# A change to a kernel

A Trainium2 kernel in raw Bass. Each change is traced through the code before it is run; then its result is given, and at the end why.

## The inputs

The reference program's inputs, by name, type and shape:

~~~text
x: float32 [16, 128, 256]
ctx_512: float32 [16, 128, 64]
L0_attn_Wk: float32 [256, 256]
L0_attn_bk: float32 [256]
L0_attn_Wv: float32 [256, 256]
L0_attn_bv: float32 [256]
L0_attn_Wr: float32 [256, 256]
L0_attn_br: float32 [256]
L0_attn_Wo: float32 [256, 256]
L0_attn_bo: float32 [256]
L0_attn_tmk: float32 [1, 1, 256]
L0_attn_tmv: float32 [1, 1, 256]
L0_attn_tmr: float32 [1, 1, 256]
L0_attn_time_decay: float32 [256]
L0_attn_time_first: float32 [256]
L0_ffn_rn_pre1: float32 [256]
L0_ffn_rn_pre2: float32 [256]
L0_ffn_rn_post1: float32 [256]
L0_ffn_rn_post2: float32 [256]
L0_ffn_rn_post: float32 [256]
L0_ffn_w_gate: float32 [256, 1024]
L0_ffn_w_up: float32 [256, 1024]
L0_ffn_w_down: float32 [1024, 256]
L0_ffn_router_w: float32 [256, 8]
L0_ffn_router_scale: float32 [256]
L0_ffn_per_expert_scale: float32 [8]
L0_ffn_we_gate: float32 [8, 256, 128]
L0_ffn_we_up: float32 [8, 256, 128]
L0_ffn_we_down: float32 [8, 128, 256]
L1_attn_Wq: float32 [2048, 256]
L1_attn_Wk: float32 [512, 256]
L1_attn_Wv: float32 [512, 256]
L1_attn_Wo: float32 [256, 2048]
L1_attn_qn_w: float32 [128]
L1_attn_kn_w: float32 [128]
L1_xattn_Wq: float32 [256, 256]
L1_xattn_Wkv_expand: float32 [512, 64]
L1_xattn_Wout: float32 [256, 256]
L1_ffn_w_gate: float32 [1024, 256]
L1_ffn_w_up: float32 [1024, 256]
L1_ffn_w_down: float32 [256, 1024]
~~~

## The kernel

This version passes the check below. Parts that the changes do not touch are left out, as marked.

~~~python
from contextlib import ExitStack
import numpy as np
import concourse.bass as bass
from concourse import mybir
ALU = mybir.AluOpType
ACT = mybir.ActivationFunctionType
AX = mybir.AxisListType
F32 = mybir.dt.float32
BF16 = mybir.dt.bfloat16
F32R = mybir.dt.float32r
P = 128
NB = 16
D = 256
KC = D // P
GB = 4
NG = NB // GB
# ... lines 17 to 23 left out
Q_HEADS, KV_HEADS, HD = 32, 8, 8
# ... lines 25 to 52 left out
def need(engine, sem, count):
    if not isinstance(count, int) or count > 0:
        engine.wait_ge(sem, count)
class Own:
# ... lines 57 to 62 left out
    def wait(self, n=None):
        self.engine.wait_ge(self.sem, self.n if n is None else n)
    def again(self):
        self.wait()
        self.engine.sem_clear(self.sem)
        self.n = 0
# ... lines 69 to 72 left out
def rounds(engine, one):
    one(0, True, False)
    with engine.Fori(1, NG - 1) as g:
        one(g, False, False)
    one(NG - 1, False, True)
def load(nc, net):
# ... lines 79 to 88 left out
    for g in range(1, NG):
# ... lines 90 to 118 left out
def aggregate(dve, net, done):
    for b in range(NB):
        dve.bn_aggr(net.mean_var[:, b, :], net.stats[:, b, :]).then_inc(done, 1)
def inverse_root(pool, own, out, value, scratch, scale, eps, half):
    own.wait(own.did(pool.tensor_scalar(scratch, value, scale, eps, ALU.mult, ALU.add)))
    return pool.tensor_tensor(out, scratch, half, ALU.pow)
def scale_of(pool, own, net, scratch, aggregated, ready, first, end):
    of = slice(first, end)
    pool.wait_ge(aggregated, end)
    inverse_root(pool, own, net.rstd[:, of], net.mean_var[:, of, 1], scratch[:, of], 1.0, LN_EPS,
                 net.half[:, of]).then_inc(ready, 1)
def layer_norm_scale(pool, own, net, scratch, aggregated, ready, head):
    for first, end in ((0, head), (head, NB)):
        scale_of(pool, own, net, scratch, aggregated, ready, first, end)
def rwkv(nc, net, sem):
    with ExitStack() as ctx:
# ... lines 135 to 145 left out
        e1, e2, e2v = sb("rw_e1", row_tile), sb("rw_e2", row_tile), sb("rw_e2v", row_tile)
        num, den, rw = sb("rw_num", dense), sb("rw_den", dense), sb("rw_out", dense)
        neg_br, exp_decay = sb("rw_neg_br", [P, KC]), sb("rw_exp_decay", [P, KC])
        neg_decay, keep = sb("rw_neg_decay", [P, KC]), sb("rw_keep", [P, 3 * KC])
        scratch, shift = sb("rw_scratch", [P, NB]), sb("rw_shift", [P, NB])
        ps = ctx.enter_context(nc.psum_tensor("rw_psum", [P, 8, BANK], F32))
# ... lines 152 to 154 left out
        aggregated = sem("rw_aggregated")
        rstd_ready = sem("rw_rstd")
        shift_ready = sem("rw_shift_ready")
# ... lines 158 to 161 left out
        lowered = sem("rw_lowered")
        projected = sem("rw_projected")
        taken = sem("rw_taken")
        z_ready, capped = sem("rw_z_ready"), sem("rw_capped")
        weight = sem("rw_weight")
        e2v_ready = sem("rw_e2v_ready")
        v_read, er_read = sem("rw_v_read"), sem("rw_er_read")
        rw_ready = sem("rw_ready")
        out_ready = sem("rw_out_ready")
        added = sem("rw_added")
        own_dve, own_pool, own_act = sem("rw_own_dve"), sem("rw_own_pool"), sem("rw_own_act")
# ... lines 173 to 180 left out
        def tokens(tile, back=0, c=None):
            rows = tile[:, 0:KC * GB * ROW].rearrange("p (g w) -> p g w", w=ROW)[:, :, 1 - back:ROW - back]
            return rows if c is None else rows[:, GB * c:GB * c + GB, :]
        def chunk(tile, c, at=0):
            return tile[:, CHUNK * c + at:CHUNK * c + at + CHUNK]
        def before(name, c=None):
            return tokens(state[name], 0, c)
        def pads(tile):
            return tile[:, 0:KC * GB * ROW].rearrange("p (g w) -> p g w", w=ROW)[:, :, 0:1]
        def by_row(tile, c=None):
            rows = tile[:].rearrange("p c (j t) -> p (c j) t", t=P)
# ... lines 192 to 197 stand in the diff
        def _(pool):
            own = Own(pool, own_pool)
            pool.memset(decay[:], 0.0).then_inc(preset, 1)
            for tile, value in ((h_high.bitcast(F32), 0.0), (h_low.bitcast(F32), 0.0), (k, FAR),
                                (e1, 0.0), (e2, 0.0), (e2v, 0.0)):
                pool.memset(pads(tile), value).then_inc(preset, 1)
            own.did(pool.memset(net.half[:], -0.5))
# ... lines 205 to 219 stand in the diff
                pe.wait_ge(normed, g + 1)
                need(pe, added, GB * (g - 2))
                need(pe, lowered, KC * g)
                for c in range(KC):
                    for j in range(GB):
                        mm = pe.transpose(ps[:, c, j * P:j * P + P], h_tok[:, j, c * P:c * P + P], ident)
                mm.then_inc(turned, 1)
            def project(g, m):
                first = isinstance(g, int) and g == 0
                for oc in range(KC):
                    need(pe, taken, 3 * KC * (g - 1) + KC * m + oc + 1)
                    bank = ps[:, 2 + 2 * m + oc, :].rearrange("p (j t) -> p j t", t=P)
                    pe.wait_ge(padded, KC * (g + 1))
                    for step, (w, h) in enumerate(((w_high, h_high), (w_low, h_high), (w_high, h_low))):
                        if first:
                            pe.wait_ge((w_rounded, w_split, w_split)[step], 2 * KC * (m + 1))
                        if step == 2:
                            pe.wait_ge(lowered, KC * (g + 1))
                        for now in range(2):
                            for c in range(KC):
                                mm = pe.matmul(bank, w[:, m, now, c, oc * P:oc * P + P], tokens(h, 1 - now, c),
# ... lines 241 to 259 stand in the diff
            ident = net.const[:, CONST["ident"]]
            pe.wait_ge(net.in_const, 16)
            pe.wait_ge(preset, 8)
            def one(g, first, last):
                if not last:
                    turn(g + 1)
                    project(g + 1, 0)
                if first:
# ... lines 268 to 285 stand in the diff
            own = Own(act, own_act)
            def round_w(m):
                act.wait_ge(net.in_rwkv[m], 16)
                for now in range(2):
                    for c in range(KC):
                        factor = col(TMK + 2 * m, c) if now else keep[:, KC * m + c:KC * m + c + 1]
                        act.activation(w_high[:, m, now, c, :], net.rwkv_w[:, m, c, :], ACT.Copy,
                                       scale=factor).then_inc(w_rounded, 1)
            def normalise(g):
                need(act, turned, g)
                for j in range(GB):
                    b = GB * g + j
                    h = act.activation(h_tok[:, j, :], net.x[:, b, :], ACT.Identity,
                                       bias=shift[:, bass.ds(b, 1)], scale=net.rstd[:, bass.ds(b, 1)])
                h.then_inc(normed, 1)
            def pad_h(g):
                act.wait_ge(turned, g + 1)
                need(act, projected, 3 * KC * g)
                for c in range(KC):
                    act.activation(tokens(h_high, 0, c), ps[:, c, :].rearrange("p (j t) -> p j t", t=P),
                                   ACT.Copy).then_inc(padded, 1)
            def take(g, m):
                tile, func, bias, scale, read, times = (
                    (k, ACT.Identity, lambda c: col(BK, c), 1.0, z_ready, KC),
                    (v, ACT.Identity, lambda c: col(BV, c), 1.0, v_read, 1),
                    (er, ACT.Exp, lambda c: neg_br[:, c:c + 1], -1.0, er_read, 1))[m]
                need(act, read, times * g)
                for c in range(KC):
                    act.wait_ge(projected, 3 * KC * g + KC * m + c + 1)
                    act.activation(tokens(tile, 0, c),
                                   ps[:, 2 + 2 * m + c, :].rearrange("p (j t) -> p j t", t=P),
                                   func, bias=bias(c), scale=scale).then_inc(taken, 1)
            def weigh(g):
                for c in range(KC):
                    act.wait_ge(z_ready, KC * g + c + 1)
                    own.did(act.activation(tokens(e2, 0, c), by_row(z, c), ACT.Relu,
                                           bias=neg_decay[:, c:c + 1], scale=-1.0))
                for c in range(KC):
                    own.did(act.activation(tokens(e1, 0, c), by_row(z, c), ACT.Relu, bias=exp_decay[:, c:c + 1]))
                own.wait(own.n - KC)
                act.activation(tokens(e2), tokens(e2), ACT.Exp, scale=-1.0).then_inc(weight, 1)
                own.wait()
                act.activation(tokens(e1), tokens(e1), ACT.Exp, scale=-1.0).then_inc(weight, 1)
                act.wait_ge(capped, KC * (g + 1))
                act.activation(rho[:], rho[:], ACT.Exp).then_inc(weight, 1)
            act.wait_ge(net.in_fvec, 16)
            act.activation(exp_decay[:], net.fvec[:, DECAY:DECAY + KC], ACT.Exp).then_inc(decay_exp, 1)
            act.wait_ge(constants, 2)
            round_w(0)
            act.wait_ge(shift_ready, 1)
            normalise(0)
            act.wait_ge(preset, 8)
            pad_h(0)
# ... lines 339 to 357 stand in the diff
                act.activation(kbd.rearrange("p u j t -> p (u j t)"), zero, ACT.Copy, scale=0.0).then_inc(net.zeroed, 1)
        @block.vector
        def _(dve):
            own = Own(dve, own_dve)
            def scan(g):
                for c in range(KC):
                    dve.wait_ge(taken, 3 * KC * g + c + 1)
                    own.did(dve.tensor_tensor_scan(chunk(state["pp"], c, 1), chunk(decay, c), chunk(k, c), FAR,
                                                   ALU.add, ALU.max))
                for c in range(KC):
                    own.wait(own.n - KC + 1 + c)
                    dve.tensor_tensor(by_row(z, c), tokens(k, 0, c), before("pp", c),
                                      ALU.subtract).then_inc(z_ready, 1)
                for c in range(KC):
                    dve.wait_ge(z_ready, KC * g + c + 1)
                    dve.tensor_scalar(rho[:, c, :], z[:, c, :], col(FIRST, c), CAP,
                                      ALU.add, ALU.min).then_inc(capped, 1)
            def lower(g):
                for c in range(KC):
                    dve.wait_ge(padded, KC * g + c + 1)
                    need(dve, projected, 3 * KC * g)
                    dve.tensor_tensor(tokens(h_low, 0, c), ps[:, c, :].rearrange("p (j t) -> p j t", t=P),
                                      tokens(h_high, 0, c).bitcast(F32), ALU.subtract).then_inc(lowered, 1)
            def divide(g):
                dve.wait_ge(er_read, g + 1)
                for i in range(2):
                    own.did(dve.reciprocal(by_pair(den, i), by_pair(den, i)))
                    own.wait()
# ... lines 386 to 391 stand in the diff
                own.did(dve.tensor_tensor_scan(state["aa"][:, 1:], e1[:], e2v[:], 0.0, ALU.mult, ALU.add))
                dve.wait_ge(weight, 3 * g + 3)
                own.wait(own.n - 1)
                own.did(dve.tensor_tensor(by_row(den), before("bb"), by_row(rho), ALU.add))
                own.wait(own.n - 1)
                dve.tensor_tensor(tokens(e2v), by_row(rho), tokens(v), ALU.mult).then_inc(v_read, 1)
                own.wait()
                dve.wait_ge(taken, 3 * KC * (g + 1))
                dve.scalar_tensor_tensor(by_row(den), tokens(er), 1.0, by_row(den), ALU.add,
                                         ALU.mult).then_inc(er_read, 1)
                dve.wait_ge(v_read, g + 1)
# ... lines 403 to 416 stand in the diff
                    own.did(dve.bn_stats(net.stats[:, b, :], net.x[:, b, :]))
                own.wait()
                for b in range(GB * g, GB * g + GB):
                    dve.bn_aggr(net.mean_var[:, b, :], net.stats[:, b, :]).then_inc(aggregated, 1)
            def find_shift(first, end):
                dve.wait_ge(aggregated, end)
                dve.scalar_tensor_tensor(shift[:, first:end], net.mean_var[:, first:end, 0], -1.0,
                                         net.rstd[:, first:end], ALU.mult, ALU.mult).then_inc(shift_ready, 1)
# ... lines 425 to 435 left out
            dve.tensor_scalar(keep[:], net.fvec[:, TMK:TMK + 3 * KC], -1.0, 1.0, ALU.mult,
                              ALU.add).then_inc(constants, 1)
            statistics(0)
# ... lines 439 to 441 left out
            dve.wait_ge(rstd_ready, 1)
            find_shift(0, GB)
            split_w(0)
            dve.wait_ge(preset, 8)
            for c in range(KC):
                own.did(dve.tensor_scalar(tokens(decay, 0, c), tokens(decay, 0, c), exp_decay[:, c:c + 1], -1.0,
                                          ALU.add, ALU.mult))
# ... lines 449 to 474 stand in the diff
        self.units, self.lag, self.at = units, lag, at
    def unit(self, t, u):
        last = isinstance(t, int) and t == NB - 1
        return (self.units + 1) * t + u + 1 + (u + self.lag > self.at and not last)
    def head(self, t):
        if isinstance(t, int) and t == 0:
            return 0
# ... lines 482 to 486 left out
def pairs(engine, one, steps=NB):
# ... lines 488 to 496 left out
def gqa(nc, net, sem):
# ... lines 498 to 510 left out
    with ExitStack() as ctx:
# ... lines 512 to 521 left out
        scratch = sb("gq_scratch", [P, NB])
        ps = ctx.enter_context(nc.psum_tensor("gq_psum", [P, 8, BANK], F32))
        TR, O = 4, 6
        aggregated = sem("gq_aggregated")
        rstd_ready = sem("gq_rstd")
# ... lines 527 to 532 left out
        taken = sem("gq_taken")
# ... lines 534 to 542 left out
        added = sem("gq_added")
# ... lines 544 to 549 left out
            def one(t, s, first, last):
                if isinstance(t, int) and t == 0:
                    return
                sp.wait_ge(keys_split, t + 1)
                if not last:
                    fetch_keys(sp, net, t + 1)
                need(sp, scored, U * (t - 1))
                set_keys(sp, net, s)
# ... lines 558 to 561 left out
        def _(pool):
            own = Own(pool, own_pool)
            ones = wide(net.ones[:, 0:U * 4], [P, U * 4, 2 * HD]).rearrange("p u (a d) -> p u a d", d=HD)
# ... lines 565 to 568 left out
            def split_h(t, s):
# ... lines 570 to 573 left out
                own.wait(own.did(pool.tensor_tensor(h_parts[:, :, 0:2, :], h, ones, ALU.mult)))
                pool.tensor_tensor(h_parts[:, :, 2:4, :], h, h_parts[:, :, 0:2, :].bitcast(F32),
                                   ALU.subtract).then_inc(h_split, 1)
            def add(t):
                pool.wait_ge(out_read, 2 * t + 2)
                pool.tensor_tensor(net.x[:, t, :], net.x[:, t, :], out.rearrange("p c g j d -> p (c g j d)"),
                                   ALU.add).then_inc(added, 1)
            scale_of(pool, own, net, scratch, aggregated, rstd_ready, 0, 1)
# ... lines 582 to 586 left out
            def one(t, s, first, last):
                split_h(t, s)
                need(pool, attended, 2 * (t - 1))
                pool.tensor_copy(values[:, s, :, 0:HD],
                                 net.ctx[:, t, :].rearrange("p (h d) -> p h d", d=HD)).then_inc(values_in, 1)
                if first:
                    scale_of(pool, own, net, scratch, aggregated, rstd_ready, 1, NB)
                if not last:
                    next_keys(t + 1, 1 - s)
                if not (isinstance(t, int) and t < 2):
                    add(t - 2)
                own.again()
            pairs(pool, one)
            fold_ffn0(pool, net)
            add(NB - 2)
            add(NB - 1)
        @block.tensor
        def _(pe):
            ident = net.const[:, CONST["ident"]]
            def head(t, c):
                pe.wait_ge(h_split, t + 1)
                need(pe, taken, half(t, c) - 1)
# ... lines 609 to 612 left out
            def scores(t, s, u):
                if u % 4 == 0:
                    pe.wait_ge(taken, half(t, u // 4) + 1)
# ... lines 616 to 620 left out
            def turn(t, s, u):
                pe.wait_ge(weighed, U * t + u + 1)
                need(pe, taken, unit(t, u) - 1)
# ... lines 624 to 627 left out
            def attend(t, s, c):
                pe.wait_ge(taken, unit(t, 4 * c + 3) + 1)
# ... lines 630 to 668 left out
        def _(act):
            def take_head(t, s, c):
                act.wait_ge(turned, half(t, c) + 1)
                need(act, scored, U * (t - 2) + 4 * c + 4)
                act.activation(h_t[:, s, 4 * c:4 * c + 4].rearrange("p u t -> p (u t)"), ps[:, bank(half, t, c), :],
                               ACT.Copy).then_inc(taken, 1)
            def weigh(t, u):
                act.wait_ge(shifted, U * t + u + 1)
                act.activation(weights[:, u % RINGS], weights[:, u % RINGS], ACT.Exp,
                               scale=SCALE).then_inc(weighed, 1)
            def take(t, s, u):
                act.wait_ge(turned, unit(t, u) + 1)
                need(act, attended, 2 * (t - 1) + u // 4 + 1)
                act.activation(weights_t[:, u % PTS], ps[:, bank(unit, t, u), :],
                               ACT.Copy).then_inc(taken, 1)
# ... lines 684 to 687 left out
            def one(t, s, first, last):
                for u in range(U):
                    if u >= LAG or not first:
                        take(*earlier(t, s, u, LAG, U))
                    if u in (3, 5) and not last:
                        take_head(t + 1, 1 - s, u // 4)
                    weigh(t, u)
                    if u in (0, 4) and not first:
                        take_out(t - 1, u // 4)
# ... lines 697 to 700 left out
            for u in range(U - LAG, U):
                take(NB - 1, 1, u)
            take_out(NB - 1, 1)
        @block.vector
        def _(dve):
            def normalise(t, s):
                need(dve, h_split, t - 1)
                dve.tensor_scalar(h_tok[:, s, :], net.x[:, t, :], net.mean_var[:, t, 0:1],
                                  net.rstd[:, bass.ds(t, 1)], ALU.subtract, ALU.mult).then_inc(normed, 1)
# ... lines 710 to 727 left out
            def divide(t, c):
                dve.wait_ge(inverted, 2 * t + c + 1)
                need(dve, added, t)
                dve.tensor_tensor(out[:, c], heads(c)[:, :, :, 0:HD], wide(rsum[:, c], [P, 4, 4, HD]),
                                  ALU.mult).then_inc(out_read, 1)
            def measure(t):
                dve.wait_ge(added, t + 1)
                dve.bn_stats(net.stats[:, t, :], net.x[:, t, :])
            def one(t, s, first, last):
                for u in range(U):
# ... lines 738 to 743 left out
                    if u in (3, 7) and not first:
                        divide(t - 1, u // 4)
                    shift(t, s, u)
                    if u == 0 and not last:
                        if first:
                            dve.wait_ge(rstd_ready, 2)
                        normalise(t + 1, 1 - s)
                    if u == 5 and not (isinstance(t, int) and t < 2):
                        measure(t - 2)
            aggregate(dve, net, aggregated)
            dve.wait_ge(rstd_ready, 1)
            normalise(0, 0)
            maximum(0, 0)
            pairs(dve, one)
            for c in range(2):
                invert(NB - 1, c)
                divide(NB - 1, c)
# ... lines 761 to 769 left out
def experts(nc, net, sem):
    STEPS = HC + EXPERTS
    with ExitStack() as ctx:
# ... lines 773 to 785 left out
        scratch, scratch2 = sb("ex_scratch", [P, NB]), sb("ex_scratch2", [P, NB])
# ... lines 787 to 791 left out
        ps = ctx.enter_context(nc.psum_tensor("ex_psum", [P, 8, BANK], F32))
        ROUTER = 6
        aggregated = sem("ex_aggregated")
        rstd_ready = sem("ex_rstd")
        normed = sem("ex_normed")
        turned = sem("ex_turned")
        taken = sem("ex_taken")
# ... lines 799 to 832 left out
        def _(pool):
# ... lines 834 to 836 left out
            for of, count in ((slice(0, GB), GB), (slice(GB, NB), NB)):
                pool.wait_ge(aggregated, count)
                var, rstd, half = net.mean_var[:, of, 1], net.rstd[:, of], net.half[:, of]
                a, b = scratch[:, of], scratch2[:, of]
# ... lines 841 to 844 left out
                pool.tensor_tensor(rstd, rstd, b, ALU.mult).then_inc(rstd_ready, 1)
            def normalise(g, n):
                pool.wait_ge(squared, 3 * GB * g + GB * (n + 1))
                link(pool.tensor_tensor(scratch3[:], squares[:, n], eps[:], ALU.add))
                pool.tensor_tensor(norm[:, n], scratch3[:], net.half[:, 0:GB], ALU.pow).then_inc(norm_ready, 1)
                own.again()
            link(pool.memset(eps[:], RMS_EPS))
            own.again()
            for q in range(STEPS):
# ... lines 854 to 856 left out
                if q == HC + 2:
                    normalise(0, 0)
            for n in (1, 2):
                normalise(0, n)
            with pool.Fori(1, NG) as g:
                for n in range(3):
                    normalise(g, n)
        @block.tensor
        def _(pe):
# ... lines 866 to 873 left out
            def route(g):
                pe.wait_ge(taken, KC * (g + 1))
# ... lines 876 to 918 left out
            def one(g, first, last):
                route(g)
                for q in range(STEPS):
                    gate_up(g, q)
                    if q > 0:
                        down(g, q - 1)
                if not last:
                    turn(g + 1)
                down(g, STEPS - 1)
            turn(0)
            rounds(pe, one)
        @block.scalar
        def _(act):
            def take(g):
                act.wait_ge(turned, g + 1)
                need(act, up_full, STEPS * g)
                for c in range(KC):
                    act.activation(h_t[:, c, :], ps[:, c, :], ACT.Copy).then_inc(taken, 1)
                for c in range(KC):
                    act.activation(h_high[:, c, :], ps[:, c, :], ACT.Copy).then_inc(h_split, 1)
# ... lines 939 to 948 left out
            def one(g, first, last):
# ... lines 950 to 969 left out
                if not last:
                    take(g + 1)
# ... lines 972 to 979 left out
            take(0)
            rounds(act, one)
            mixture_squares(NG - 1)
            sum_squares(NG - 1)
        @block.vector
        def _(dve):
# ... lines 986 to 988 left out
            def normalise(g):
                need(dve, turned, g)
                for j in range(GB):
                    b = GB * g + j
                    h = dve.tensor_scalar(h_tok[:, j, :], net.x[:, b, :], net.mean_var[:, b, 0:1],
                                          net.rstd[:, bass.ds(b, 1)], ALU.subtract, ALU.mult)
                h.then_inc(normed, 1)
# ... lines 996 to 1001 left out
            def choose(g):
# ... lines 1003 to 1009 left out
                link(dve.tensor_tensor(above[:], above[:], equal[:], ALU.add))
                link(dve.tensor_reduce(rank[:], above[:], AX.X, ALU.add))
                link(dve.scalar_tensor_tensor(share[:], rank[:], float(TOP), prob[:], ALU.is_lt, ALU.mult))
                link(dve.tensor_reduce(total[:], share[:], AX.X, ALU.add))
# ... lines 1014 to 1039 left out
            def weigh(g, e):
# ... lines 1041 to 1045 left out
                for j in range(GB):
# ... lines 1047 to 1049 left out
                    else:
                        w = dve.scalar_tensor_tensor(mixture[:, j, :], y, share[:, j, e:e + 1],
                                                     mixture[:, j, :], ALU.mult, ALU.add)
# ... lines 1053 to 1055 left out
            def combine(g):
# ... lines 1057 to 1062 left out
                for j in range(GB):
                    dve.tensor_tensor(mixture[:, j, :], mixture[:, j, :], dense[:, j, :],
                                      ALU.add).then_inc(summed, 1)
# ... lines 1066 to 1070 left out
            def add_sum(g):
                own.wait()
                for j in range(GB):
                    b = GB * g + j
                    own.did(dve.tensor_tensor(net.x[:, b, :], net.x[:, b, :], mixture[:, j, :], ALU.add))
            def measure(g):
                own.wait()
                for j in range(GB):
                    b = GB * g + j
                    own.did(dve.bn_stats(net.stats[:, b, :], net.x[:, b, :]))
            def one(g, first, last):
                for q in range(STEPS):
# ... lines 1083 to 1086 left out
                    if q == 0 and not first:
                        weigh(g - 1, EXPERTS - 1)
# ... lines 1089 to 1096 left out
                    if q == HC and not last:
                        normalise(g + 1)
                    if q == HC + 1:
                        scale_dense(g)
                    if q >= HC + 1:
                        weigh(g, q - HC - 1)
# ... lines 1103 to 1105 left out
                own.again()
            aggregate(dve, net, aggregated)
            dve.wait_ge(rstd_ready, 1)
            normalise(0)
            dve.wait_ge(rstd_ready, 2)
            rounds(dve, one)
            own.did(dve.engine_nop())
            weigh(NG - 1, EXPERTS - 1)
            combine(NG - 1)
            scale_sum(NG - 1)
            add_sum(NG - 1)
            measure(NG - 1)
def windowed(nc, net, sem):
# ... lines 1119 to 1133 left out
    with ExitStack() as ctx:
# ... lines 1135 to 1149 left out
        top, bias = sb("wi_top", [P, 2, 4]), sb("wi_bias", [P, 2, 4])
        total, inverse = sb("wi_total", [P, 2, 4]), sb("wi_inverse", [P, 2, 4])
        scratch, scratch2 = sb("wi_scratch", [P, NB]), sb("wi_scratch2", [P, 4])
        eps = sb("wi_eps", [P, 4])
        mask, ident_b = sb("wi_mask", [P, 4, P], BF16), sb("wi_ident", [P, P], BF16)
        ps = ctx.enter_context(nc.psum_tensor("wi_psum", [P, 8, BANK], F32))
        aggregated = sem("wi_aggregated")
        rstd_ready = sem("wi_rstd")
# ... lines 1158 to 1181 left out
        output = sem("wi_output")
        added = sem("wi_added")
# ... lines 1184 to 1209 left out
        def _(pool):
# ... lines 1211 to 1214 left out
            layer_norm_scale(pool, own, net, scratch, aggregated, rstd_ready, 1)
            def find_scale(what, t, s, g):
# ... lines 1217 to 1220 left out
                link(pool.tensor_tensor(scratch2[:], sums[:, at], eps[:], ALU.add))
# ... lines 1222 to 1226 left out
            def join(what, t, s, g):
# ... lines 1228 to 1230 left out
                added_up = pool.tensor_tensor(straight[:, at], straight[:, at], crossed[:, at], ALU.add)
# ... lines 1232 to 1236 left out
            def normalise(t, g):
                pool.wait_ge(inverted, U * t + g + 1)
                pool.tensor_tensor(weights[:, g % 2], weights[:, g % 2], wide(inverse[:, g % 2], [P, 4, P]),
                                   ALU.mult).then_inc(normalised, 1)
            def one(t, s, first, last):
                for g in range(U):
                    items = [item for item in ahead(t, s, g, last) if item[0] != "v"]
                    for item in items[:1]:
                        find_scale(*item)
                    normalise(t, g)
                    for item in items[:1]:
                        join(*item)
                    for item in items[1:]:
                        join(*item)
                        find_scale(*item)
                own.again()
# ... lines 1253 to 1263 left out
        def _(pe):
# ... lines 1265 to 1337 left out
            def project_out(t, g):
                pe.wait_ge(attended_taken, U * t + g + 1)
                pe.wait_ge(out_low_ready, U * t + g + 1)
                if g == 0:
                    need(pe, added, t)
# ... lines 1343 to 1350 left out
                mm.then_inc(output, 1)
# ... lines 1352 to 1388 left out
        def _(act):
            def take(what, t, s, g):
# ... lines 1391 to 1419 left out
            def weigh(t, g):
                w = U * t + g
                act.wait_ge(bias_ready, w + 1)
                need(act, turned_p, w - 1)
                need(act, inverted, w - 1)
                for j in range(4):
                    act.activation(weights[:, g % 2, j, :], ps[:, SC + g % 2, j * P:j * P + P], ACT.Exp,
                                   bias=bias[:, g % 2, j:j + 1], scale=scale[:, g, j:j + 1],
                                   accum_out=total[:, g % 2, j:j + 1]).then_inc(weighed, 1)
            def take_attended(t, g):
                act.wait_ge(attended, U * t + g + 1)
                need(act, output, U * t + g - 1)
                act.activation(out_high[:, g % 2].rearrange("p j t -> p (j t)"), ps[:, AV, :],
                               ACT.Copy).then_inc(attended_taken, 1)
            def one(t, s, first, last):
                for g in range(U):
                    for item in ahead(t, s, g, last):
                        take(*item)
                    weigh(t, g)
# ... lines 1439 to 1454 left out
            for item, name in zip(FIRST_ITEMS, PIECES[6:]):
                take(*item)
# ... lines 1457 to 1462 left out
        def _(dve):
# ... lines 1464 to 1466 left out
            def normalise(t, s):
                if not (isinstance(t, int) and t < 2):
                    dve.wait_ge(turned, number("h", t - 2) + 1)
                dve.tensor_scalar(h_tok[:, s, :], net.x[:, t, :], net.mean_var[:, t, 0:1],
                                  net.rstd[:, bass.ds(t, 1)], ALU.subtract, ALU.mult).then_inc(normed, 1)
# ... lines 1472 to 1477 left out
            def split_out(t, g):
                dve.wait_ge(attended_taken, U * t + g + 1)
                need(dve, output, U * t + g - 1)
# ... lines 1481 to 1483 left out
            def rotate(what, t, s, g):
# ... lines 1485 to 1492 left out
                dve.tensor_reduce(sums[:, at], square[:, square_slot(what, t, s, g)], AX.X,
                                  ALU.add).then_inc(summed, 1)
# ... lines 1495 to 1512 left out
            def shift(t, g):
# ... lines 1514 to 1517 left out
                dve.scalar_tensor_tensor(bias[:, g % 2], top[:, g % 2], -1.0, scale[:, g], ALU.mult,
# ... lines 1519 to 1529 left out
            def finish(t):
                dve.wait_ge(output, U * (t + 1))
                dve.tensor_tensor(net.x[:, t, :], net.x[:, t, :], ps[:, OUT, 0:D], ALU.add).then_inc(added, 1)
                dve.wait_ge(added, t + 1)
                own.did(dve.bn_stats(net.stats[:, t, :], net.x[:, t, :]))
            def one(t, s, first, last):
                for g in range(U):
                    if g == 0 and not last:
                        normalise(t + 1, 1 - s)
# ... lines 1539 to 1556 left out
                own.again()
            aggregate(dve, net, aggregated)
            dve.wait_ge(rstd_ready, 1)
            normalise(0, 0)
# ... lines 1561 to 1564 left out
            dve.wait_ge(rstd_ready, 2)
            for name, row, factor in (("q", "L1_attn_qn_w", 1.0), ("k", "L1_attn_kn_w", float(DH) ** 0.5)):
                w = net.rows[:, ROWS[row]]
                half = DH // 2
                own.did(dve.scalar_tensor_tensor(tables[f"cos_{name}"][:], w, 1.0, net.const[:, CONST["cos"]],
                                                 ALU.add, ALU.mult))
                for to, source in ((0, half), (half, 0)):
                    own.did(dve.scalar_tensor_tensor(
                        tables[f"sin_{name}"][:, to:to + half], w[:, source:source + half], 1.0,
                        net.const[:, CONST["sin"].start + to:CONST["sin"].start + to + half], ALU.add, ALU.mult))
# ... lines 1575 to 1591 left out
def cross(nc, net, sem):
# ... lines 1593 to 1604 left out
    with ExitStack() as ctx:
# ... lines 1606 to 1615 left out
        scratch = sb("cr_scratch", [P, NB])
        mask, ident_b = sb("cr_mask", [P, 4, P], BF16), sb("cr_ident", [P, P], BF16)
        ps = ctx.enter_context(nc.psum_tensor("cr_psum", [P, 8, BANK], F32))
        aggregated = sem("cr_aggregated")
        rstd_ready = sem("cr_rstd")
# ... lines 1621 to 1625 left out
        taken = sem("cr_taken")
# ... lines 1627 to 1635 left out
        out_ready = sem("cr_out_ready")
# ... lines 1637 to 1639 left out
        added = sem("cr_added")
# ... lines 1641 to 1644 left out
            def one(t, s, first, last):
                need(sp, projected, 2 * (t - 1))
                sp.dma_start(context[:, s], net.dram["ctx_t"][t]).then_inc(context_in[s], 16)
            pairs(sp, one)
        @block.gpsimd
        def _(pool):
            own = Own(pool, own_pool)
            layer_norm_scale(pool, own, net, scratch, aggregated, rstd_ready, 1)
# ... lines 1653 to 1655 left out
            def one(t, s, first, last):
                pool.wait_ge(proj_taken, 2 * t + 1)
                need(pool, scored, U * (t - 1))
                for c in range(KC):
                    pool.tensor_tensor(kbd[:, s, c], qk[:, s, 1, c:c + 1, :].broadcast_to([P, 2, P]),
                                       wide(net.const[:, CONST["half"]], [P, 2, P]), ALU.mult).then_inc(spread, 1)
                split_ffn1(t)
                own.again()
            def split_ffn1(t):
# ... lines 1665 to 1668 left out
                for hi, _, w in matrices:
                    own.did(pool.tensor_tensor(hi, w, net.ones[:], ALU.mult))
# ... lines 1671 to 1676 left out
        def _(pe):
            ident = net.const[:, CONST["ident"]]
            def turn_h(t, s):
                pe.wait_ge(normed, t + 1)
                if begun(t, 2):
                    pe.wait_ge(taken, number("p", t - 2, 2) + 1)
# ... lines 1683 to 1685 left out
            def project_qk(t, s):
                pe.wait_ge(context_in[s], (t - s) * 8 + 16)
                need(pe, added, t - 2)
# ... lines 1689 to 1692 left out
                pe.wait_ge(taken, number("h", t) + 1)
# ... lines 1694 to 1715 left out
            def turn_weights(t, s, u):
                pe.wait_ge(weighed, U * t + u + 1)
                if u == 0:
                    pe.wait_ge(taken, number("h", t + 1) + 1 if not (isinstance(t, int) and t == NB - 1)
                               else number("p", t - 1, 2) + 1)
                elif u == 1:
                    need(pe, out_ready, KC * t)
                else:
                    pe.wait_ge(taken, number("p", t, u - 2) + 1)
# ... lines 1725 to 1727 left out
            def attend(t, s, u):
                pe.wait_ge(taken, number("p", t, u) + 1)
# ... lines 1730 to 1737 left out
            def turn_out(t):
                pe.wait_ge(out_taken, t + 1)
                pe.wait_ge(taken, number("p", t, 3) + 1)
# ... lines 1741 to 1743 left out
            def turn_out_f(t):
                pe.wait_ge(out_ready, KC * (t + 1))
                pe.wait_ge(proj_taken, 2 * (t + 3) if not (isinstance(t, int) and t >= NB - 2) else 2 * NB)
                if isinstance(t, int) and t >= NB - 2:
                    pe.wait_ge(added, t)
# ... lines 1749 to 1798 left out
        def _(act):
            def take_h(t):
                act.wait_ge(turned, number("h", t) + 1)
                need(act, projected, 2 * t - 1)
                act.activation(h_t.rearrange("p c t -> p (c t)"), ps[:, bank_of("h"), 0:D],
                               ACT.Copy).then_inc(taken, 1)
# ... lines 1805 to 1815 left out
            def weigh(t, s, u):
                act.wait_ge(shifted, U * t + u + 1)
                act.activation(weights[:, s, u], weights[:, s, u], ACT.Exp, scale=SCALE).then_inc(weighed, 1)
            def take_weights(t, s, u):
                act.wait_ge(turned, number("p", t, u) + 1)
                need(act, attended, U * (t - 1) + u + 1)
                act.activation(weights_t[:, u], ps[:, bank_of("p", u), :], ACT.Copy).then_inc(taken, 1)
# ... lines 1823 to 1830 left out
            def one(t, s, first, last):
                if begun(t, 2):
                    take_out_f(t - 2)
                for u in range(U):
# ... lines 1835 to 1844 left out
                    weigh(t, s, u)
# ... lines 1846 to 1859 left out
        def _(dve):
# ... lines 1861 to 1863 left out
            def normalise(t, s):
                if begun(t, 2):
                    dve.wait_ge(turned, number("h", t - 2) + 1)
                dve.tensor_scalar(h_tok[:, s, :], net.x[:, t, :], net.mean_var[:, t, 0:1],
                                  net.rstd[:, bass.ds(t, 1)], ALU.subtract, ALU.mult).then_inc(normed, 1)
# ... lines 1869 to 1876 left out
            def divide(t):
                dve.wait_ge(out_turned, t + 1)
                heads = ps[:, bank_of("o"), :].rearrange("p (h v) -> p h v", v=VW)
                link(dve.reciprocal(rsum[:], heads[:, :, XHD]))
                need(dve, out_f_turned, t)
                by_unit = ps[:, bank_of("o"), :].rearrange("p (u c j v) -> p c u j v", u=U, c=KC, v=VW)
                shares = rsum.rearrange("p (u c j) -> p c u j", u=U, c=KC)
                for c in range(KC):
                    dve.tensor_tensor(out[:, c], by_unit[:, c, :, :, 0:XHD], wide(shares[:, c], [P, U, 2, XHD]),
                                      ALU.mult).then_inc(out_ready, 1)
            def finish(t):
                dve.wait_ge(result, t + 1)
                dve.tensor_tensor(net.x[:, t, :], net.x[:, t, :], ps[:, PJ, 0:D], ALU.add).then_inc(added, 1)
                dve.wait_ge(added, t + 1)
                own.did(dve.bn_stats(net.stats[:, t, :], net.x[:, t, :]))
            def one(t, s, first, last):
                if not last:
                    normalise(t + 1, 1 - s)
                for u in range(U):
                    shift(t, s, u)
                    if u == 1 and begun(t, 2):
                        finish(t - 2)
                    if u == 3 and not first:
                        divide(t - 1)
                own.again()
            aggregate(dve, net, aggregated)
            dve.wait_ge(rstd_ready, 1)
            normalise(0, 0)
# ... lines 1905 to 1907 left out
            dve.wait_ge(rstd_ready, 2)
            pairs(dve, one)
            finish(NB - 2)
            divide(NB - 1)
            finish(NB - 1)
def silu_ffn(nc, net, sem):
    with ExitStack() as ctx:
# ... lines 1915 to 1920 left out
        scratch = sb("ff_scratch", [P, NB])
        ps = ctx.enter_context(nc.psum_tensor("ff_psum", [P, 8, BANK], F32))
        DOWN, TURN = 4, 6
        aggregated = sem("ff_aggregated")
        rstd_ready = sem("ff_rstd")
# ... lines 1926 to 1934 left out
        added = sem("ff_added")
# ... lines 1936 to 1938 left out
        def _(sp):
            with sp.Fori(0, NG) as g:
                sp.wait_ge(added, GB * (g + 1))
                sp.dma_start(net.dram["out"].rearrange("(g j) t d -> g t j d", j=GB)[g],
                             net.x.rearrange("p (g j) d -> p g j d", j=GB)[:, g]).then_inc(stored, 16)
            sp.wait_ge(stored, 16 * NG)
        @block.gpsimd
        def _(pool):
            own = Own(pool, net.own_last)
            layer_norm_scale(pool, own, net, scratch, aggregated, rstd_ready, GB)
# ... lines 1949 to 1985 left out
            def one(g, first, last):
                for q in range(HC):
                    gate_up(g, q)
                    if q > 0:
                        down(g, q - 1)
                if not last:
                    turn(g + 1)
                down(g, HC - 1)
# ... lines 1994 to 1997 left out
        def _(act):
            def take(g):
                act.wait_ge(turned, g + 1)
                need(act, up_full, HC * g)
                for c in range(KC):
                    act.activation(h_high[:, c, :], ps[:, TURN + c, :], ACT.Copy).then_inc(h_split, 1)
            def one(g, first, last):
                for q in range(HC):
                    act.wait_ge(gate_full, HC * g + q + 1)
                    need(act, low_ready, HC * g + q - 1)
                    act.activation(gated[:, q % 2, :], ps[:, 2 * (q % 2), :], ACT.Silu).then_inc(silu_done, 1)
                    act.wait_ge(hidden_ready, HC * g + q + 1)
                    need(act, down_done, HC * g + q - 1)
                    act.activation(high[:, q % 2, :], gated[:, q % 2, :], ACT.Copy).then_inc(high_ready, 1)
                if not last:
                    take(g + 1)
# ... lines 2014 to 2016 left out
        def _(dve):
            def normalise(g):
                need(dve, turned, g)
                for j in range(GB):
                    b = GB * g + j
                    h = dve.tensor_scalar(h_tok[:, j, :], net.x[:, b, :], net.mean_var[:, b, 0:1],
                                          net.rstd[:, bass.ds(b, 1)], ALU.subtract, ALU.mult)
                h.then_inc(normed, 1)
            def finish(g):
                dve.wait_ge(down_done, HC * (g + 1))
                for j in range(GB):
                    b = GB * g + j
                    dve.tensor_tensor(net.x[:, b, :], net.x[:, b, :],
                                      ps[:, DOWN + j // 2, (j % 2) * D:(j % 2) * D + D], ALU.add).then_inc(added, 1)
# ... lines 2031 to 2050 left out
            dve.wait_ge(rstd_ready, 1)
            normalise(0)
            dve.wait_ge(rstd_ready, 2)
            rounds(dve, one)
            finish(NG - 1)
def decoder(nc, dram):
    with ExitStack() as ctx:
# ... lines 2058 to 2064 left out
        net = Net()
        net.dram, net.places, net.spent = dram, {}, []
        net.fvec, net.rows, net.const = sb("fvec", [P, KC * len(FVEC)]), sb("rows", [P, ROWS_N]), sb("const", [P, CONST_N])
        net.x, net.ctx = sb("x", [P, NB, D]), sb("ctx", [P, NB, CTX])
        net.stats = sb("stats", [P, NB, 6])
        net.mean_var, net.rstd = sb("mean_var", [P, NB, 2]), sb("rstd", [P, NB])
        net.ones, net.half = sb("ones", [P, P]), sb("minus_half", [P, NB * EXPERTS])
        net.router_w = sb("router_w", [P, KC, EXPERTS])
        net.wq, net.wk = placed("wq", [P, KC, HEADS * DH]), placed("wk", [P, KC, KVH * DH])
        net.wv, net.wo = placed("wv", [P, KC, KVH * DH]), placed("wo", [P, HEADS, D])
        net.in_fvec, net.in_const, net.in_rows = sem("in_fvec"), sem("in_const"), sem("in_rows")
        net.in_rwkv, net.in_ctx = [sem(f"in_rwkv{m}") for m in range(4)], sem("in_ctx")
        net.in_ffn0, net.in_attn1, net.in_late = sem("in_ffn0"), sem("in_attn1"), sem("in_late")
        net.in_x = [sem(f"in_x{g}") for g in range(NG)]
# ... lines 2079 to 2100 left out
        net.xwq, net.xwout = sb("xwq", [P, KC, D]), sb("xwout", [P, KC, D])
        net.xwkv, net.own_last = sb("xwkv", [CTX, 2 * D]), sem("own_last")
        net.gate1, net.up1 = placed("gate1", [P, KC, HIDDEN]), placed("up1", [P, KC, HIDDEN])
        net.down1 = placed("down1", [P, HC, D])
        windowed(nc, net, sem)
        net.gate1_high, net.up1_high = sb("gate1_high", [P, KC, HIDDEN], F32R), sb("up1_high", [P, KC, HIDDEN], F32R)
        net.down1_high = sb("down1_high", [P, HC, D], F32R)
        net.gate1_low, net.up1_low, net.down1_low = (
            in_place(nc, f"{n}_low", net.places[n], w.shape)
            for n, w in (("gate1", net.gate1), ("up1", net.up1), ("down1", net.down1)))
# ... lines 2111 to 2165 left out
~~~

## The check

Each version is built for the chip and then run in the instruction-level simulator with its race detector on. The run must end, and the outputs must be finite and agree with the reference within bounds. A version can fail by a data race, a semaphore race, a deadlock, NaN or inf, wrong values, a read of memory that it has not written, or a refusal by the build. The simulator fills memory that was never written with NaN and refuses most reads of bytes that still belong to an earlier tile.

## Change 1, to the kernel above

~~~diff
--- before.py
+++ after.py
@@ -192,6 +192,8 @@
             return rows if c is None else rows[:, GB * c:GB * c + GB, :]
         def by_pair(tile, i):
             return tile[:, :, 2 * P * i:2 * P * i + 2 * P]
+        def out_bank(g):
+            return 2 if g == NG - 1 else 0
         def col(base, c):
             return net.fvec[:, base + c:base + c + 1]
         @block.gpsimd
@@ -205,15 +207,11 @@
             own.wait(own.n)
             scale_of(pool, own, net, scratch, aggregated, rstd_ready, 0, GB)
             pool.memset(net.ones[:], 1.0).then_inc(preset, 1)
-            def one(g, first, last):
-                pool.wait_ge(weight, 3 * g + 1)
-                pool.wait_ge(taken, 3 * KC * g + 2 * KC)
-                pool.tensor_tensor(tokens(e2v), tokens(e2), tokens(v), ALU.mult).then_inc(e2v_ready, 1)
-            scale_of(pool, own, net, scratch, aggregated, rstd_ready, GB, NB)
+            for first, end in ((GB, 2 * GB), (2 * GB, NB)):
+                scale_of(pool, own, net, scratch, aggregated, rstd_ready, first, end)
             pool.wait_ge(net.keys_in, 16)
             pool.wait_ge(net.in_const, 16)
             split_keys(pool, Own(pool, net.own_keys), net)
-            rounds(pool, one)
         @block.tensor
         def _(pe):
             def turn(g):
@@ -241,19 +239,22 @@
                                                start=(step == 0 and now == 0 and c == 0),
                                                stop=(step == 2 and now == 1 and c == KC - 1))
                     mm.then_inc(projected, 1)
-            def bias(g, last):
-                if not last:
-                    pe.wait_ge(lowered, KC * (g + 3))
-                need(pe, added, GB * g)
+            def bias(g):
+                if g == NG - 1:
+                    pe.wait_ge(taken, 3 * KC * g + KC)
+                else:
+                    pe.wait_ge(lowered, KC * min(g + 3, NG))
+                    need(pe, added, GB * g)
                 bo = net.rows[0:1, ROWS["L0_attn_bo"]].unsqueeze(1).broadcast_to([1, 2, D])
                 for i in range(2):
-                    pe.matmul(ps[:, i, :].rearrange("p (j d) -> p j d", d=D), net.ones[0:1, 0:P], bo,
+                    pe.matmul(ps[:, out_bank(g) + i, :].rearrange("p (j d) -> p j d", d=D), net.ones[0:1, 0:P], bo,
                               start=True, stop=False)
             def output(g):
                 for j in range(GB):
                     pe.wait_ge(rw_ready, 2 * g + j // 2 + 1)
                     for c in range(KC):
-                        mm = pe.matmul(ps[:, j // 2, (j % 2) * D:(j % 2) * D + D], rw[:, c, j * P:j * P + P],
+                        mm = pe.matmul(ps[:, out_bank(g) + j // 2, (j % 2) * D:(j % 2) * D + D],
+                                       rw[:, c, j * P:j * P + P],
                                        net.rwkv_w[:, 3, c, :], start=False, stop=(j % 2 == 1 and c == KC - 1))
                     if j % 2 == 1:
                         mm.then_inc(out_ready, 1)
@@ -268,18 +269,17 @@
                     pe.wait_ge(net.in_rwkv[3], 16)
                     pe.wait_ge(net.in_rows, 16)
                 else:
-                    bias(g - 1, last)
+                    bias(g - 1)
+                    output(g - 1)
                 if not last:
                     project(g + 1, 1)
-                if not first:
-                    output(g - 1)
-                if not last:
                     project(g + 1, 2)
             turn(0)
             for m in range(3):
                 project(0, m)
-            rounds(pe, one)
-            bias(NG - 1, True)
+            for g in range(NG):
+                one(g, g == 0, g == NG - 1)
+            bias(NG - 1)
             output(NG - 1)
         @block.scalar
         def _(act):
@@ -339,19 +339,25 @@
             round_w(1)
             round_w(2)
             act.wait_ge(decay_exp, 2)
-            for m in range(3):
-                take(0, m)
+            take(0, 0)
             act.wait_ge(shift_ready, 2)
-            def one(g, first, last):
-                if not last:
+            normalise(1)
+            take(0, 1)
+            weigh(0)
+            take(0, 2)
+            own.again()
+            def one(g):
+                pad_h(g)
+                take(g, 0)
+                if g + 1 < NG:
+                    act.wait_ge(shift_ready, 3)
                     normalise(g + 1)
-                    pad_h(g + 1)
+                take(g, 1)
                 weigh(g)
-                if not last:
-                    for m in range(3):
-                        take(g + 1, m)
+                take(g, 2)
                 own.again()
-            rounds(act, one)
+            for g in range(1, NG):
+                one(g)
             act.wait_ge(projected, 3 * KC * NG)
             zero = net.ones[:, 0:1].broadcast_to([P, KV_HEADS * 4 * P])
             for kbd in net.kbd:
@@ -386,6 +392,9 @@
                     dve.tensor_tensor(by_pair(rw, i), by_pair(num, i), by_pair(den, i),
                                       ALU.mult).then_inc(rw_ready, 1)
             def accumulate(g):
+                dve.wait_ge(weight, 3 * g + 1)
+                dve.wait_ge(taken, 3 * KC * g + 2 * KC)
+                dve.tensor_tensor(tokens(e2v), tokens(e2), tokens(v), ALU.mult).then_inc(e2v_ready, 1)
                 dve.wait_ge(weight, 3 * g + 2)
                 own.did(dve.tensor_tensor_scan(state["bb"][:, 1:], e1[:], e2[:], 0.0, ALU.mult, ALU.add))
                 dve.wait_ge(e2v_ready, g + 1)
@@ -403,14 +412,16 @@
                 own.did(dve.tensor_tensor(by_row(num), before("aa"), tokens(e2v), ALU.add))
                 own.wait()
             def add(g):
-                for j in range(GB):
-                    dve.wait_ge(out_ready, 2 * g + j // 2 + 1)
-                    b = GB * g + j
-                    dve.tensor_tensor(net.x[:, b, :], net.x[:, b, :], ps[:, j // 2, (j % 2) * D:(j % 2) * D + D],
-                                      ALU.add).then_inc(added, 1)
-                for j in range(GB):
-                    dve.wait_ge(added, GB * g + j + 1)
-                    dve.bn_stats(net.stats[:, GB * g + j, :], net.x[:, GB * g + j, :])
+                for i in range(2):
+                    dve.wait_ge(out_ready, 2 * g + i + 1)
+                    for j in (2 * i, 2 * i + 1):
+                        b = GB * g + j
+                        dve.tensor_tensor(net.x[:, b, :], net.x[:, b, :],
+                                          ps[:, out_bank(g) + i, (j % 2) * D:(j % 2) * D + D],
+                                          ALU.add).then_inc(added, 1)
+                    for j in (2 * i, 2 * i + 1):
+                        dve.wait_ge(added, GB * g + j + 1)
+                        dve.bn_stats(net.stats[:, GB * g + j, :], net.x[:, GB * g + j, :])
             def statistics(g):
                 dve.wait_ge(net.in_x[g], 16)
                 for b in range(GB * g, GB * g + GB):
@@ -449,26 +460,32 @@
             own.did(dve.memset(pads(decay), FAR))
             lower(0)
             split_w(1)
+            statistics(1)
             split_w(2)
-            for g in range(1, NG):
-                statistics(g)
             dve.wait_ge(rstd_ready, 2)
-            find_shift(GB, NB)
+            find_shift(GB, 2 * GB)
             dve.wait_ge(shift_ready, 2)
             own.wait()
             own.again()
             def one(g, first, last):
                 scan(g)
+                if first:
+                    for later in range(2, NG):
+                        statistics(later)
+                    dve.wait_ge(rstd_ready, 3)
+                    find_shift(2 * GB, NB)
+                else:
+                    divide(g - 1)
                 if not last:
                     lower(g + 1)
-                if not first:
-                    divide(g - 1)
                 accumulate(g)
-                if not first:
+                if not first and not last:
                     add(g - 1)
                 own.again()
-            rounds(dve, one)
+            for g in range(NG):
+                one(g, g == 0, g == NG - 1)
             divide(NG - 1)
+            add(NG - 2)
             add(NG - 1)
 class Ring:
     def __init__(self, units, lag, at):
~~~

### Trace

1. Hunks in order.
 - `out_bank(g)`: 2 for g = 3, else 0.
 - Pool: the `e2v` product and its `rounds` go; `scale_of` is split in three (ends 4, 8, 16), so `rstd_ready` reaches 3.
 - PE: new waits in `bias`; `output` uses `out_bank`; `output(g-1)` moves to directly after `bias(g-1)`; the loop is unrolled.
 - ACT: `pad_h`, `normalise`, `take` and `weigh` are reordered, with a wait for `shift_ready` 3.
 - DVE: `accumulate` makes `e2v`; `add` is regrouped by pair.
 - DVE start and loop: `statistics(2)` and `(3)` move into `one(0)`; `divide` comes before `lower`; `add(g-1)` is skipped on the last trip, and `add(NG - 2)` runs after `divide(NG - 1)`.

2. Statistics counts. `aggregated` gets 4 from `statistics(0)`, 8 from `statistics(1)`, and 16 inside `one(0)`. Pool waits for 4, 8 and 16. DVE waits for `rstd_ready` 1, 2 and 3, and `shift_ready` follows 1, 2, 3. `scan(0)` stands before the late statistics and needs only `take(0, 0)`, which ACT issues before it waits for `shift_ready` 2. No cycle arises here.

3. Who writes `e2v` now? In `accumulate(g)`, DVE waits for `weight` 3g+1 (the `e2` Exp) and `taken` 6g+4 (`take(g, 1)`, so `v`), then writes with `.then_inc(e2v_ready, 1)`. The scan that reads it sits behind `dve.wait_ge(e2v_ready, g + 1)`. The last earlier reader is the `num` addition, closed by `own.wait()` at the end of `accumulate(g-1)`. Pads were set by Pool, and DVE passed `preset` 8. Operands are SBUF on VectorE, which is legal.

4. Could ACT overwrite `e2` or `v` too early? `weigh(g)` needs `z_ready` from `scan(g)`, which DVE issues after `accumulate(g-1)`, where the product's completion and the `bb` scan's were awaited. `take(g, 1)` needs `v_read` g, set after that product completed. Both hold.

5. Deadlock, first trips. PE `one(0)`: `turn(1)` needs `normed` 2 and `lowered` 2. `normalise(1)` follows `take(0, 0)`, and `lower(0)` is in the DVE prologue. `project(1, 0)` needs `lowered` 4, from `lower(1)` in DVE `one(0)`. That needs `pad_h(1)`, which ACT reaches after `take(0, 2)`. `take(0, 2)` needs only `project(0, 2)`, already issued, since `er_read` is needed at 0. This trip runs through.

6. Middle trip, g = 1. `lower(2)` stands before `accumulate(1)` and needs `pad_h(2)`, which follows `take(1, 2)` on ACT. That needs `er_read` 1 from `accumulate(0)` and `project(1, 2)`, which PE issued in `one(0)`. `turn(2)` needs `normed` 3, after `shift_ready` 3 in DVE `one(0)`. `bias(0)` needs `lowered` 6; `output(0)` needs `rw_ready` from `divide(0)`, before `lower(2)`. `add(0)` closes the trip, raising `added` to 4.

7. Trip g = 2. `turn(3)` needs `added` 4, from step 6. `bias(1)` needs `lowered` 8, given by `lower(3)` in DVE `one(2)`; its `pad_h(3)` needs `projected` 18, from `project(2, 2)` in PE `one(1)`. `output(1)` gets `rw_ready` 4 from `divide(1)`, and `add(1)` raises `added` to 8. No wait is circular.

8. PSUM. `bias(2)` writes banks 0 and 1 after `lowered` 8 and `added` 8, so neither `lower(3)` nor `add(1)` still reads them. `bias(3)` writes banks 2 and 3, which `project(3, 0)` filled and `take(3, 0)` read; `pe.wait_ge(taken, 3 * KC * g + KC)` is 20, exactly after both copies. `add(2)` reads banks 0 and 1 meanwhile, so the collision named by the Trainium skill's page "PSUM — Partial Sum Buffer" has no shared bank here. Two columns of groups share each bank, but the single `start=True` per bank is unchanged.

9. `rw` is a single buffer: `rw = sb("rw_out", dense)`, written as `by_pair(rw, i)` and read as `rw[:, c, j * P:j * P + P]`, with no index by group. What stops `divide(g)` from overwriting it while `output(g-1)` reads? `divide` itself waits only for `er_read` and its own reciprocals. The protection lay in `add(g-1)`: its wait for `out_ready` 2(g-1)+2 means PE finished `output(g-1)`.

10. By trip: `divide(1)` in `one(2)` follows `add(0)` in `one(1)`; `divide(2)` in `one(3)` follows `add(1)` in `one(2)`. Both are ordered. For `divide(3)`, `if not first and not last:` skips `add(2)` in `one(3)`, and the tail is `divide(NG - 1)`, then `add(NG - 2)`. The wait for `out_ready` 6 now comes after the write of `rw`.

11. Does another wait order `output(2)` before `divide(3)`? After `divide(2)` in `one(3)`, DVE runs `accumulate(3)`, waiting for `weight` up to 12, `taken` 22 and 24, and its own semaphores. The `taken` counts come from ACT, fed at latest by `project(3, 2)`, which PE issues in `one(2)`. `output(2)` is in PE `one(3)`, after that. ACT's `weigh(3)` depends on `z_ready` and `capped` from DVE. `er_read` 4 is DVE's own. No increment issued after the `output(2)` matmuls reaches DVE before the `rw` write; only `out_ready` 5 and 6 would, and those are waited for in `add(2)`.

12. Could PE simply be early enough? `output(2)` starts once `rw_ready` 5 arrives, so `accumulate(3)` may well outlast it. That is timing, not order: the overview page of the Trainium skill says engines synchronize only through semaphores. The matmul reads of `rw` and the `tensor_tensor` writes to the same bytes are therefore unordered on every schedule.

13. Remaining places. `net.x` in `add(2)` is written after its `normalise` readers. `num` and `den` are touched only by DVE. `bias(3)` need not wait for `added` 12, since its banks differ. `output(3)` waits for `rw_ready` 7 and 8. Nothing else stands out.

14. Weighing: no deadlock shows in the printed waits, and the counts agree. The one fault is the missing order between `output(2)` reading `rw` and `divide(3)` writing it, which does not depend on the schedule for a detector that follows semaphores. Even if the values came out right by timing, the race detector should report the conflict on `rw_out`. The forecast is a data race.

Verdict before the run: it fails with a data race (chance of passing: 6 in 100).

### Result

The version failed with a data race.

~~~text
RaceCondition: Single-core race (core 0)
WRITE(rw_out) without proper synchronization with prior op READ(rw_out) which is PE instruction #343, but this WRITE is only synchronized with PE instructions through #340.
Prior Instruction I-567 :  PE Matmult wait:S[rw_ready]>=5 out=[dt.float32@rw_psum_set:[[4096, 128], [1, 256]]] in=[dt.float32@rwkv_w_set+1536:[[2048, 128], [1, 256]], dt.float32@rw_out_set:[[1024, 128], [1, 128]]] start_tensor_calc=False stop_tensor_calc=False tile_size=(128, 128) tile_position=(0, 0) 
Current Instruction I-1063 : DVE TensorTensor wait:S[rw_own_dve]>=1 out=[dt.float32@rw_out_set:[[1024, 128], [512, 2], [1, 256]]] in=[dt.float32@rw_num_set:[[1024, 128], [512, 2], [1, 256]], dt.float32@rw_den_set:[[1024, 128], [512, 2], [1, 256]]] op=AluOpType.mult  update:S[rw_ready]++1
~~~

## Trying a fix

Steps 10 and 11 found it: I-567, waiting for `rw_ready` 5, is the `output(2)` read (PE #343); I-1063 is the `rw` write of `divide(3)`, synchronized through #340. The repair supplies `out_ready` 2g inside `divide(g)`, keeping `divide(3)` ahead of `add(2)`.

~~~diff
--- before.py
+++ after.py
@@ -387,4 +387,5 @@
             def divide(g):
                 dve.wait_ge(er_read, g + 1)
+                need(dve, out_ready, 2 * g)
                 for i in range(2):
                     own.did(dve.reciprocal(by_pair(den, i), by_pair(den, i)))
~~~

For g = 3 the wait is for `out_ready` 6, raised by the last matmul of `output(2)`, so all its reads of `rw` precede the write. That matmul needs only `rw_ready` 6 from `divide(2)`, `lowered` 8 and `added` 8, all earlier, so no cycle arises. For g = 1 and 2, `add(g-1)` has already waited for the same count. The remaining risk is a second race hidden in the reordered trips or left-out lines; none shows in the printed waits. Chance of passing: 88 in 100.

The patched version passed the check.

The patched version passed: the race on `rw_out` is gone in the simulator and no hidden fault showed (not run on a chip). The patch cures it with slightly more order than needed: the first reciprocal and pair 0 wait for 6, where pair 0 needs 5. "needs only `rw_ready` 6" is false: in program order that matmul also stands behind `project(3, 2)`, which waits for `taken` 17 and 18. No other hunk was tested alone.

## Why change 1 failed

The rule is that an engine may rewrite bytes that another engine reads only when it is ordered behind the last of those reads, by a semaphore count posted after that read and waited for directly or through other engines. The overview page says that engines synchronize only through semaphores and calls unsynced access a real hazard. Before the change, `add(g - 1)` always ran ahead of `divide(g)`, in the tail too, and its waits for `out_ready` protected `rw`. A chip could give wrong sums, though `accumulate(3)` in between may hide it (not run).

The trace in hindsight. The forecast was right. Steps 9 to 11 decided it: the single `rw`, the `out_ready` wait moved behind `divide(3)`, and no other count that covers `output(2)`. The #340 of the message fits step 11: `project(3, 2)` is the last PE work that `taken` 24 covers, and two bias matmuls stand between it and #343. Step 5's "needs only `project(0, 2)`" is false in program order: `take(0, 2)` also stands behind `weigh(0)`, which waits for `z_ready` and `capped` from `scan(0)`. Those need `take(0, 0)`, which comes earlier, so there is still no cycle. Recounted and holding: `taken` 20 for `bias(3)`, `lowered` 8 for `bias(1)` and `bias(2)`, `projected` 18 for `pad_h(3)`, and `weight` 12. The patched version passes with one added wait, which settles for the simulator the deadlock questions of steps 5 to 7 and whether the bytes of the banks in step 8 were free to write.

To carry over. When a change moves or skips a call on one engine, list the semaphore waits inside that call and check which later reads and writes relied on them, above all the rewrites of single buffers, and check the unrolled last trip and the tail as well.
